# A change to a kernel

A Trainium2 kernel in raw Bass. Each change is traced through the code before it is run; then its result is given, and at the end why.

## The inputs

From the reference program:

~~~python
kernel_name = 'mk_adj_preln_d2_adj_256_10ca76'
~~~

The reference program's inputs, by name, type and shape:

~~~text
x: float32 [8, 2048, 256]
adj: int32 [2048, 2048]
L0_gnn_Wq: float32 [256, 256]
L0_gnn_bq: float32 [256]
L0_gnn_Wk: float32 [256, 256]
L0_gnn_bk: float32 [256]
L0_gnn_Wv: float32 [256, 256]
L0_gnn_bv: float32 [256]
L0_gnn_Wo: float32 [256, 256]
L0_gnn_bo: float32 [256]
L0_gnn_gamma: float32 [256]
L0_gnn_beta: float32 [256]
L1_gnn_W: float32 [4, 256, 64]
L1_gnn_a: float32 [4, 128]
~~~

## The kernel

This version passes the check below. Parts that the changes do not touch are left out, as marked.

~~~python
from contextlib import ExitStack
import concourse.bass as bass
from concourse import mybir
ALU = mybir.AluOpType
ACT = mybir.ActivationFunctionType
AX = mybir.AxisListType
F32 = mybir.dt.float32
F32R = mybir.dt.float32r
BF16 = mybir.dt.bfloat16
I32 = mybir.dt.int32
I8 = mybir.dt.int8
F8 = mybir.dt.float8e4
P = 128
F = 256
FH = F // P
N = 2048
NB = 8
H = 4
D = F // H
PAIRS = H // 2
BLK = N // P
TW = 512
T = N // TW
TB = TW // P
CHUNK = 256
KPC = CHUNK // P
CH = N // CHUNK
# ... lines 28 to 32 left out
SPC = PAIRS * KPC
STEPS = CH * SPC
HALF = STEPS // 2
CPH = CH // 2
BSTEPS = T * STEPS
GPH = CPH * PAIRS
NCONST = 10
LAG = 2
ES = 6
NS = GPH + 3
# ... lines 43 to 56 stand in the diff
    link(ins)
    dve.memset(eps_var, 0.0)
    for j in range(n):
        ins = dve.bn_aggr(mv[:, j, :], stats[:, j, :])
    link(ins)
def ln_rsqrt(dve, link, part, y, a, eps_var, mv):
    if part == 0:
        link(dve.tensor_scalar(eps_var, mv[:, :, 1], EPS, None, ALU.add))
        link(dve.tensor_scalar(y.bitcast(I32), eps_var.bitcast(I32), -0.5, MAGIC, ALU.mult, ALU.add))
    else:
        link(dve.scalar_tensor_tensor(out=a, in0=y, scalar=-0.5, in1=y, op0=ALU.mult, op1=ALU.mult))
        link(dve.tensor_tensor(a, a, eps_var, ALU.mult))
        link(dve.scalar_tensor_tensor(out=y, in0=a, scalar=1.5, in1=y, op0=ALU.add, op1=ALU.mult))
def linker(dve, chain, before, part=None):
    count = [0 if part is None else 2 + (2 + 3 * (part - 1) if part else 0)]
    def link(ins):
        count[0] += 1
        ins.then_inc(chain, 1)
        dve.wait_ge(chain, before + count[0])
    return link
def layer0(nc, mask, x, adjT, wqT, wkT, wvT, woT, bq, bk, bv, bo, gamma, beta, x1, nb):
    with ExitStack() as ctx:
        def sb(name, shape, dt=F32):
            return ctx.enter_context(nc.sbuf_tensor(name, shape, dt))
        def ps(name, shape, dt=F32):
# ... lines 82 to 88 stand in the diff
        ident = sb("ident", [P, P])
# ... lines 90 to 106 stand in the diff
        r_s = sb("r_s", [P, TW], F32R)
        ctxT = sb("ctxT", [P, PAIRS, TW])
        xr = sb("xr", [P, TB, F])
        hy = sb("hy", [P, TB, F])
# ... lines 111 to 116 left out
        psS = ps("psS", [P, 2, 2, TW])
        psN = ps("psN", [P, PAIRS, TW])
        psD = ps("psD", [P, TW])
        psM = ps("psM", [P, TW])
        const_in = sem("const_in")
        adj_in = [sem(f"adj_in{i}") for i in range(2)]
        mask_done = [sem(f"mask_done{i}") for i in range(2)]
# ... lines 124 to 146 stand in the diff
        num_done = sem("num_done")
        numcopy_done = sem("numcopy_done")
        sums_done = sem("sums_done")
        sums_read = sem("sums_read")
# ... lines 151 to 153 left out
        bcast_done = sem("bcast_done")
# ... lines 155 to 158 left out
        hr_done = sem("hr_done")
        hb_done = sem("hb_done")
        y_done = sem("y_done")
        yn_done = sem("yn_done")
        affine_chain = sem("affine_chain")
# ... lines 164 to 173 stand in the diff
        HALVES = 2 * T
        GROUPS = HALVES * GPH
        SUMS = T * (2 * GPH - PAIRS)
        def sums_until(half, i):
# ... lines 178 to 180 left out
        def place(s):
            return s % STEPS // SPC * KPC + s % KPC, s // KPC % PAIRS
        def chunk_sums_until(s):
            return s // SPC * KPC + s % KPC + 1
        def later_stage(s):
            half = s // HALF - 1
            tile, st = divmod(s - HALF, STEPS)
            if s >= BSTEPS + HALF - EARLY:
# ... lines 189 to 206 stand in the diff
                        sp.wait_ge(mask_done[k], t)
                    sp.dma_start(stage[k], adj_v[:, 8 * k:8 * k + 8, t * TW:(t + 1) * TW]).then_inc(adj_in[k], 16)
            def load_residual(b, t):
                sp.wait_ge(x1_out, b * (16 * T) + 16 * t + 16)
                sp.dma_start(xr[:, :, :], tile_of(x_v, b, t)).then_inc(xr_in, 16)
            def store(b, t):
                sp.wait_ge(o_done, b * T + t + 1)
# ... lines 214 to 241 stand in the diff
                for b in range(nb - 1):
                    batch(b, False)
            batch(nb - 1, True)
            sp.wait_ge(x1_out, nb * T * 16 + 16)
        @block.gpsimd
        def _(pool):
# ... lines 248 to 253 left out
            chain(pool.memset(ident[:, :], 0.0))
            pool.affine_select(out=ident[:, :], in_=ident[:, :], compare_op=ALU.not_equal, fill=1.0,
# ... lines 256 to 280 left out
            pool.wait_ge(const_in, 16 * NCONST)
            def step(b, s):
                half, ss, t, st = later_stage(s)
                i = ss - PICK_AT
                if half is not None and 0 <= i < GPH:
                    pair, slot = i % PAIRS, (half * GPH + i) % NS
                    if half % 2 == 0 and i < 2 * PAIRS:
                        if i >= PAIRS:
                            pool.wait_ge(norm_done, b * GROUPS + half * GPH + i + 1)
                            if half >= 2:
                                pool.wait_ge(oproj_done, b * (2 * T) + half)
                            pool.tensor_tensor(ctxT[:, pair, :], num[:, (slot - PAIRS) % NS, :], num[:, slot, :],
                                               ALU.add).then_inc(ctx_done, 1)
                    else:
                        pool.wait_ge(norm_done, b * GROUPS + half * GPH + i + 1)
                        before = (half, i - PAIRS) if i >= PAIRS else (half - 1, GPH + i - PAIRS)
                        pool.wait_ge(ctx_done, b * SUMS + sums_until(*before))
                        pool.tensor_tensor(ctxT[:, pair, :], ctxT[:, pair, :], num[:, slot, :], ALU.add)                            .then_inc(ctx_done, 1)
                if half is not None and half % 2 == 1 and ss == RES_AT + 2:
                    pool.wait_ge(hr_done, b * T + half // 2 + 1)
                    pool.tensor_tensor(hy[:, :, :], hy[:, :, :], b_o[:, None, :].to_broadcast([P, TB, F]),
                                       ALU.add).then_inc(hb_done, 1)
                if t is not None and st == LN_AT + 6:
                    pool.wait_ge(yn_done, b * T + t + 1)
                    pool.tensor_tensor(hy[:, :, :], hy[:, :, :], g_row[:, None, :].to_broadcast([P, TB, F]),
                                       ALU.mult).then_inc(affine_chain, 1)
                    pool.wait_ge(affine_chain, b * (2 * T) + 2 * t + 1)
                    pool.wait_ge(xr_in, b * (16 * T) + 16 * t + 16)
                    pool.tensor_tensor(hy[:, :, :], hy[:, :, :], xr[:, :, :], ALU.add).then_inc(affine_chain, 1)
                    pool.wait_ge(affine_chain, b * (2 * T) + 2 * t + 2)
# ... lines 311 to 365 stand in the diff
                    g = s // 2 - LAG
                    act.wait_ge(num_done, b * GROUPS + g + 1)
                    if g >= NS:
                        act.wait_ge(ctx_done, b * SUMS + sums_until((g - NS) // GPH, (g - NS) % GPH))
                    act.activation(num[:, g % NS, :], psN[:, g % PAIRS, :], ACT.Copy).then_inc(numcopy_done, 1)
                if half is not None and ss == SUMS_AT:
                    act.wait_ge(sums_done, b * (BSTEPS // 2) + (half + 1) * CPH * KPC)
                    if half >= 1:
                        act.wait_ge(r_done, b * HALVES + half)
                    act.activation(r_f[:, :], psD[:, :], ACT.Copy).then_inc(sums_read, 1)
                if half is not None and ss == SPLIT_AT:
                    act.wait_ge(inv_done, b * HALVES + half + 1)
                    if half >= 1:
                        act.wait_ge(bcast_done, b * GROUPS + half * GPH)
                    act.activation(r_s[:, :], r_f[:, :], ACT.Copy).then_inc(inv_hi_done, 1)
                if s < BSTEPS:
                    act.wait_ge(clip_done, b * BSTEPS + s + 1)
                    act.activation(e_sb[:, s % ES], e_sb[:, s % ES], ACT.Exp, scale=SCALE).then_inc(exp_done, 1)
                if half is not None and half % 2 == 1 and ss == RES_AT:
                    t = half // 2
# ... lines 386 to 475 stand in the diff
                if half is not None and 0 <= i < GPH:
                    slot = (half * GPH + i) % NS
                    dve.wait_ge(bcast_done, b * GROUPS + half * GPH + i + 1)
                    dve.wait_ge(numcopy_done, b * GROUPS + half * GPH + i + 1)
                    dve.tensor_tensor(num[:, slot, :], num[:, slot, :], psM[:, :], ALU.mult).then_inc(norm_done, 1)
            def step(b, s):
                half, ss, t, st = later_stage(s)
                if s % 2 == 0:
                    normalize(b, s)
                if t is not None and st in (PROJ_AT + 1, PROJ_AT + 3):
                    j = (st - PROJ_AT) // 2
                    dve.wait_ge(oproj_done, b * (2 * T) + 2 * t + j + 1)
                    dve.wait_ge(hb_done, b * T + t + 1)
                    dve.tensor_tensor(hy[:, 2 * j:2 * j + 2, :], psM[:, :].rearrange("p (a f) -> p a f", a=2),
                                      hy[:, 2 * j:2 * j + 2, :], ALU.add).then_inc(y_done, 1)
                if s < BSTEPS:
                    kb, _ = place(s)
                    cols = slice(s // STEPS * TW, (s // STEPS + 1) * TW)
                    if s >= ES:
                        dve.wait_ge(sums_done, b * (BSTEPS // 2) + chunk_sums_until(s - ES))
                    dve.wait_ge(scores_done, b * BSTEPS + s + 1)
                    dve.scalar_tensor_tensor(
                        out=e_sb[:, s % ES], in0=psS[:, s % 2], scalar=-CLIP_RAW,
                        in1=mask[:, kb, cols][:, None, :].to_broadcast([P, 2, TW]),
                        op0=ALU.max, op1=ALU.min).then_inc(clip_done, 1)
                if s % 2 == 1:
                    normalize(b, s)
                if half is not None and INV_AT <= ss < INV_AT + TB:
                    cols = slice((ss - INV_AT) * P, (ss - INV_AT + 1) * P)
                    if ss == INV_AT:
                        dve.wait_ge(sums_read, b * HALVES + half + 1)
                    ins = dve.reciprocal(r_f[:, cols], r_f[:, cols])
                    if ss == INV_AT + TB - 1:
                        ins.then_inc(inv_done, 1)
                if half is not None and ss == SPLIT_AT:
                    dve.wait_ge(inv_hi_done, b * HALVES + half + 1)
                    dve.scalar_tensor_tensor(out=r_s[:, :], in0=r_s[:, :].bitcast(F32), scalar=lo_rows[:, 0:1],
                                             in1=r_f[:, :], op0=ALU.mult, op1=ALU.add).then_inc(r_done, 1)
                if t is not None and LN_AT <= st < LN_AT + 6:
                    n = b * T + t
                    if st == LN_AT:
                        dve.wait_ge(y_done, 2 * n + 2)
                        ln_moments(dve, linker(dve, ln2_chain, n * LN), mv2, st2, var2[:, :], lambda j: hy[:, j, :], TB)
                    elif st < LN_AT + 5:
                        part = st - LN_AT - 1
                        ln_rsqrt(dve, linker(dve, ln2_chain, n * LN, part), part, rs2[:, :], tmp2[:, :], var2[:, :], mv2)
                    else:
                        for j in range(TB):
# ... lines 524 to 617 stand in the diff
                    return
                (kb, pair), g = place(u), u // KPC
                pe.wait_ge(exp_done, b * BSTEPS + u + 1)
                if u % KPC == 0 and g >= PAIRS:
                    pe.wait_ge(numcopy_done, b * GROUPS + g - 1)
                for i in range(2):
                    hd = 2 * pair + i
                    ins = pe.matmul(psN[64 * i:64 * i + 64, pair, :], v_sb[:, kb, hd * D:(hd + 1) * D],
                                    e_sb[:, u % ES, i, :], start=u % KPC == 0, stop=u % KPC == KPC - 1,
                                    skip_group_check=True)
                if u % KPC == KPC - 1:
                    ins.then_inc(num_done, 1)
            def denominators(b, u):
                if not 0 <= u < BSTEPS or place(u)[1] != PAIRS - 1:
                    return
                c = u // SPC % CPH
                first, last = u % HALF == KPC, u % HALF == HALF - 1
                if first and u >= HALF:
                    pe.wait_ge(sums_read, b * HALVES + u // HALF)
                for hd in range(H):
                    slot = (u - KPC * (PAIRS - 1 - hd // 2)) % ES
                    ins = pe.matmul(psD[32 * hd:32 * hd + 32, :], hot[:, c, :],
                                    e_sb[:, slot, hd % 2, :], start=first, stop=last,
                                    skip_group_check=True)
                ins.then_inc(sums_done, 1)
            def broadcast(b, s):
                half, ss, _, _ = later_stage(s)
                i = ss - PICK_AT
                if half is not None and 0 <= i < GPH:
                    n = half * GPH + i
                    if i == 0:
# ... lines 649 to 655 stand in the diff
                    j = (st - PROJ_AT) // 2
                    if j == 0:
                        pe.wait_ge(ctx_done, b * SUMS + sums_until(2 * t + 1, GPH - 1))
                    else:
                        pe.wait_ge(y_done, b * (2 * T) + 2 * t + 1)
                    for a in range(2):
                        col = (2 * j + a) * P
                        for pair in range(PAIRS):
                            ins = pe.matmul(psM[:, a * F:(a + 1) * F], ctxT[:, pair, col:col + P],
# ... lines 665 to 693 stand in the diff
KC = 4
KCH = BLK // KC
TT = 2
TH = T // TT
SW = TT * TW
# ... lines 699 to 706 left out
SIGN_LEAD = 10
# ... lines 708 to 721 left out
def layer1(nc, mask, x1, w, a1, a2, out, nb):
    with ExitStack() as ctx:
        def sb(name, shape, dt=F32):
            return ctx.enter_context(nc.sbuf_tensor(name, shape, dt))
        def ps(name, shape, dt=F32):
            return ctx.enter_context(nc.psum_tensor(name, shape, dt))
        def sem(name):
            return ctx.enter_context(nc.semaphore(name))
# ... lines 730 to 735 left out
        ident = sb("ident1", [P, P])
        xin = sb("xin1", [P, 2, TB, F])
        stats = sb("stats1", [P, TB, 6])
        mv = sb("mv1", [P, BLK, 2])
        var = sb("var1", [P, BLK])
        rs = sb("rs1", [P, BLK])
        tmp = sb("tmp1", [P, BLK])
        hT = sb("hT1", [P, FH, TW])
# ... lines 744 to 768 left out
        const_in = sem("const1_in")
# ... lines 770 to 774 left out
        x_in = [sem(f"x1_in{i}") for i in range(2)]
        ln_chain = sem("ln1_chain")
        h_done = sem("h1_done")
        tr_done = sem("tr1_done")
        hT_done = sem("hT1_done")
# ... lines 780 to 791 left out
        q_done = sem("q_done")
# ... lines 793 to 814 left out
        x_v = x1.rearrange("b (t j p) f -> b t p j f", p=P, j=TB)
        out_v = out.rearrange("b (t j p) f -> b t p j f", p=P, j=TB)
        def tile_of(v, b, t):
            return v[b:b + 1, t:t + 1].rearrange("o q p j f -> (o q p) j f")
# ... lines 819 to 832 left out
        def _(sp):
            def load_x(b, t):
                n = b * T + t
                if n >= 2:
                    sp.wait_ge(tr_done, n - 1)
                sp.dma_start(xin[:, t % 2], tile_of(x_v, b, t)).then_inc(x_in[t % 2], 16)
            def exchange_max(b):
                sp.wait_ge(mxp_done, b + 1)
# ... lines 841 to 860 left out
            def store(b, t):
                sp.wait_ge(fin_done, b * T + t + 1)
                sp.dma_start(tile_of(out_v, b, t), o_sb[:, TB * t:TB * t + TB, :]).then_inc(out_done[t], 16)
# ... lines 864 to 886 left out
        def _(pool):
            def mix(UN):
                b, u = divmod(UN, U)
                hd, t = divmod(u, T)
                r, blocks = red[:, UN % 2], slice(TB * t, TB * t + TB)
# ... lines 892 to 899 left out
            def divide(UN):
                b, u = divmod(UN, U)
                hd, t = divmod(u, T)
                r, blocks = red[:, UN % 2], slice(TB * t, TB * t + TB)
# ... lines 904 to 908 left out
            def finish(b, t):
                rows = slice(TB * t, TB * t + TB)
# ... lines 911 to 940 left out
        def _(act):
            def signs(n, part):
# ... lines 943 to 951 left out
                for k in (2 * part, 2 * part + 1):
                    ins = act.activation(ring_s[:, n % RING, k, :], eiB[:, V % 2, :], ACT.Sign,
                                         bias=ejb[:, b % 2, KC * c + k, hd:hd + 1])
# ... lines 955 to 963 left out
            for g in range(FIRST, LAST):
                n, part = divmod(g + SIGN_LEAD, 2)
# ... lines 966 to 1004 left out
        def _(dve):
# ... lines 1006 to 1041 left out
            def edge_terms(b):
# ... lines 1043 to 1046 left out
                rows = rs[:, :, None].to_broadcast([P, BLK, H])
# ... lines 1048 to 1119 left out
        def _(pe):
            def work(g):
# ... lines 1122 to 1128 left out
                for j in range(TB):
# ... lines 1130 to 1132 left out
                    for k in range(KC):
                        kb = KC * c + k
# ... lines 1135 to 1145 left out
            for g in range(FIRST, LAST):
# ... lines 1147 to 1160 left out
                for i in range(2):
                    for b, t in tile_at(g, WH_AT1[i]):
# ... lines 1163 to 1167 left out
                        for k in range(2):
                            nodes = slice((2 * i + k) * P, (2 * i + k + 1) * P)
# ... lines 1170 to 1180 left out
def build(nc, x, adjT, wqT, wkT, wvT, woT, bq, bk, bv, bo, gamma, beta, w, a1, a2, out):
    x1 = nc.dram_tensor("x_between", [NB, N, F], F32).ap()
# ... lines 1183 to 1208 left out
~~~

## The check

Each version is built for the chip and then run in the instruction-level simulator with its race detector on. The run must end, and the outputs must be finite and agree with the reference within bounds. A version can fail by a data race, a semaphore race, a deadlock, NaN or inf, wrong values, a read of memory that it has not written, or a refusal by the build. The simulator fills memory that was never written with NaN and refuses most reads of bytes that still belong to an earlier tile.

## Change 1, to the kernel above

~~~diff
--- before.py
+++ after.py
@@ -43,14 +43,13 @@
 LN = 13
 SUMS_AT, INV_AT, SPLIT_AT, PICK_AT, RES_AT = 2, 2, 6, 8, 8
 PROJ_AT, LN_AT = 2, 6
-QUERY_AT = (6, 9)
 EARLY = 2
 TAIL = HALF + LN_AT + 7 - EARLY
-STATS_AT = (-32, -16, 6, 11)
-H_AT = (-27, -11, 11, 16)
-TR_AT = (2, 7, 12, 17)
-Q_AT = 13
+STATS_AT = (-32, -25, -18, -11)
+H_AT = (-27, -20, -13, -6)
+K_AT = (1, 5, 9, 13)
 MASK_AT = 5
+GAP = 17
 def ln_moments(dve, link, mv, stats, eps_var, rows, n):
     for j in range(n):
         ins = dve.bn_stats(stats[:, j, :], rows(j))
@@ -82,7 +81,7 @@
             return ctx.enter_context(nc.psum_tensor(name, shape, dt))
         def sem(name):
             return ctx.enter_context(nc.semaphore(name))
-        w_s = sb("w_s", [P, 2, 3 * FH, F], F32R)
+        w_s = sb("w_s", [P, 3 * FH, F])
         w_o = sb("w_o", [P, FH, F])
         b_q, b_k = sb("b_q", [P, PAIRS]), sb("b_k", [P, PAIRS])
         b_v, b_o, g_row, be_row = (sb(n, [P, F]) for n in ("b_v", "b_o", "g_row", "be_row"))
@@ -90,17 +89,17 @@
         hot = sb("hot", [P, CPH, 32])
         lo_rows = sb("lo_rows", [P, 1])
         pick = sb("pick", [P, GPH, P], F32R)
-        xin = sb("xin", [P, 2, TB, F])
+        xin = sb("xin", [P, T, TB, F])
+        hT = sb("hT", [P, 2, FH, TW])
         qT = sb("qT", [P, PAIRS, N])
-        kS = sb("kS", [P, H, N], F32R)
+        kT = sb("kT", [P, PAIRS, N])
         v_sb = sb("v_sb", [P, BLK, F])
         stats = sb("stats", [P, TB, 6])
         mv = sb("mv", [P, TB, 2])
         var = sb("var", [P, TB])
-        rs = sb("rs", [P, BLK])
-        nmr = sb("nmr", [P, BLK])
+        rs = sb("rs", [P, 2, BLK])
+        nmr = sb("nmr", [P, 2, BLK])
         tmp = sb("tmp", [P, TB])
-        qM = sb("qM", [P, 2, 2, H, TW], F32R)
         e_sb = sb("e_sb", [P, ES, 2, TW])
         num = sb("num", [P, NS, TW])
         r_f = sb("r_f", [P, TW])
@@ -124,23 +123,18 @@
         ident_done = sem("ident_done")
         consts_done = sem("consts_done")
         pool_chain = sem("pool_chain")
-        x_in = [sem(f"x_in{i}") for i in range(2)]
+        x_in = [sem(f"x_in{i}") for i in range(T)]
         ln_chain, ln2_chain = sem("ln_chain"), sem("ln2_chain")
         stats_done = sem("stats_done")
         h_done = sem("h_done")
         tr_done = sem("tr_done")
-        w_hi_done, w_lo_done = sem("w_hi_done"), sem("w_lo_done")
-        hT_hi_done, hT_lo_done = sem("hT_hi_done"), sem("hT_lo_done")
-        qT_done = sem("qT_done")
+        hT_done = [sem(f"hT_done{c}") for c in range(FH)]
         kproj_done = sem("kproj_done")
-        khi_done = sem("khi_done")
-        klo_done = sem("klo_done")
+        k_done = sem("k_done")
         vproj_done = sem("vproj_done")
         v_done = sem("v_done")
         qproj_done = sem("qproj_done")
-        qhi_done = sem("qhi_done")
-        qlo_once = sem("qlo_once")
-        qlo_done = sem("qlo_done")
+        q_done = sem("q_done")
         scores_done = sem("scores_done")
         clip_done = sem("clip_done")
         exp_done = sem("exp_done")
@@ -164,10 +158,6 @@
         o_done = sem("o_done")
         x1_out = sem("x1_out")
         stage = [e_sb[:, 0:4, :, :].rearrange("p s a w -> p (s a) w").bitcast(I32), num[:, 0:8, :].bitcast(I32)]
-        w_f = v_sb[:, 0:3 * FH, :]
-        def hT(t, part, c=None):
-            halves = qM[:, 1, part, FH * (t % 2):FH * (t % 2) + FH, :]
-            return halves if c is None else halves[:, c, :]
         adj_v = adjT.rearrange("(k p) n -> p k n", p=P)
         x_v = x.rearrange("b (t j p) f -> b t p j f", p=P, j=TB)
         x1_v = x1.rearrange("b (t j p) f -> b t p j f", p=P, j=TB)
@@ -189,18 +179,19 @@
                 tile, st = T, s - (BSTEPS + HALF - EARLY)
             return (half if 0 <= half < HALVES else None, s % HALF,
                     tile - 1 if 1 <= tile <= T else None, st)
-        def next_query(s):
-            t = s // STEPS + 1
-            return (t if t < T and s % STEPS < HALF else None), s % STEPS
+        def turned(t):
+            return psN if t else psS[:, 0]
+        def turned_at(t):
+            return K_AT[t - 1] + 1 if t else 0
         def tile_of(v, b, t):
             return v[bass.ds(b, 1), t:t + 1].rearrange("o q p j f -> (o q p) j f")
         block = ctx.enter_context(nc.Block())
         @block.sync
         def _(sp):
-            def load_x(b, t, first=False):
-                if not (first and t < 2):
-                    sp.wait_ge(tr_done, b * T + t - 1)
-                sp.dma_start(xin[:, t % 2], tile_of(x_v, b, t)).then_inc(x_in[t % 2], 16)
+            def load_x(b, t):
+                if b:
+                    sp.wait_ge(tr_done, (b - 1) * T + t + 1)
+                sp.dma_start(xin[:, t], tile_of(x_v, b, t)).then_inc(x_in[t], 16)
             def load_adjacency(t):
                 for k in range(2):
                     if t >= 1:
@@ -214,28 +205,23 @@
                 sp.dma_start(tile_of(x1_v, b, t), hy[:, :, :]).then_inc(x1_out, 16)
             def batch(b, last):
                 if not last:
-                    load_x(b + 1, 0)
-                    load_x(b + 1, 1)
-                for t in range(T - 1):
+                    for t in range(T):
+                        load_x(b + 1, t)
+                for t in range(T):
                     load_residual(b, t)
                     store(b, t)
-                load_residual(b, T - 1)
-                if not last:
-                    load_x(b + 1, 2)
-                    load_x(b + 1, 3)
-                store(b, T - 1)
-            load_x(0, 0, True)
-            load_x(0, 1, True)
-            for dst, src in ((w_f[:, 0:2], wkT), (w_f[:, 2:4], wvT), (w_f[:, 4:6], wqT), (w_o[:, :, :], woT)):
+            load_x(0, 0)
+            load_x(0, 1)
+            for dst, src in ((w_s[:, 0:2], wkT), (w_s[:, 2:4], wvT), (w_s[:, 4:6], wqT), (w_o[:, :, :], woT)):
                 sp.dma_start(dst, src.rearrange("(c p) n -> p c n", p=P)).then_inc(const_in, 16)
             sp.dma_start(b_q[:, :], bq).then_inc(const_in, 16)
             sp.dma_start(b_k[:, :], bk).then_inc(const_in, 16)
             for dst, src in ((b_v, bv), (b_o, bo), (g_row, gamma), (be_row, beta)):
                 sp.dma_start(dst[:, :], src.partition_broadcast(P)).then_inc(const_in, 16)
             load_adjacency(0)
-            load_x(0, 2, True)
+            load_x(0, 2)
+            load_x(0, 3)
             load_adjacency(1)
-            load_x(0, 3, True)
             load_adjacency(2)
             load_adjacency(3)
             if nb > 1:
@@ -311,55 +297,30 @@
                     pool.tensor_tensor(hy[:, :, :], hy[:, :, :], be_row[:, None, :].to_broadcast([P, TB, F]),
                                        ALU.add).then_inc(o_done, 1)
             for b in range(nb):
-                for s in range(HALF, BSTEPS + TAIL):
-                    step(b, s)
+                for s in range(BSTEPS + (GAP if b + 1 < nb else TAIL)):
+                    if s >= HALF:
+                        step(b, s)
+                    if b and s < TAIL - GAP:
+                        step(b - 1, BSTEPS + GAP + s)
         @block.scalar
         def _(act):
-            def q_high(b, t, pair):
-                act.wait_ge(qT_done, b * (T * PAIRS) + t * PAIRS + pair + 1)
-                for i in range(2):
-                    rows = slice(64 * i, 64 * i + 64)
-                    for j in range(2):
-                        ins = act.activation(qM[64 * j:64 * j + 64, t % 2, 0, 2 * pair + i, :],
-                                             qT[rows, pair, t * TW:(t + 1) * TW], ACT.Copy)
-                ins.then_inc(qhi_done, 1)
-            def q_low_twice(b, t, pair):
-                act.wait_ge(qlo_once, b * (T * PAIRS) + t * PAIRS + pair + 1)
-                for i in range(2):
-                    rows, other = slice(64 * i, 64 * i + 64), slice(64 - 64 * i, 128 - 64 * i)
-                    hd = 2 * pair + i
-                    ins = act.activation(qM[other, t % 2, 1, hd, :], qM[rows, t % 2, 1, hd, :].bitcast(F32), ACT.Copy)
-                ins.then_inc(qlo_done, 1)
             def prepare(b, v):
                 for t in range(T):
                     if v == H_AT[t]:
                         act.wait_ge(stats_done, b * T + t + 1)
                         for j in range(TB):
                             n = TB * t + j
-                            ins = act.activation(xin[:, t % 2, j, :], xin[:, t % 2, j, :], ACT.Relu,
-                                                 bias=nmr[:, n:n + 1], scale=rs[:, n:n + 1])
+                            ins = act.activation(xin[:, t, j, :], xin[:, t, j, :], ACT.Relu,
+                                                 bias=nmr[:, b % 2, n:n + 1], scale=rs[:, b % 2, n:n + 1])
                         ins.then_inc(h_done, 1)
-                    if v == TR_AT[t] + 1:
+                    if v == turned_at(t):
                         act.wait_ge(tr_done, b * T + t + 1)
-                        act.activation(hT(t, 0), psS[:, 0, :, :], ACT.Copy).then_inc(hT_hi_done, 1)
-                    pair = v - TR_AT[t] - 2
-                    if 0 <= pair < PAIRS:
-                        act.wait_ge(kproj_done, b * (T * PAIRS) + t * PAIRS + pair + 1)
-                        for i in range(2):
-                            rows = slice(64 * i, 64 * i + 64)
-                            ins = act.activation(kS[rows, 2 * pair + i, t * TW:(t + 1) * TW],
-                                                 psS[rows, 1, pair, :], ACT.Identity,
-                                                 bias=b_k[rows, pair:pair + 1])
-                        ins.then_inc(khi_done, 1)
-                    pair = v - TR_AT[t] - 3
-                    if 0 <= pair < PAIRS:
-                        act.wait_ge(qproj_done, b * (T * PAIRS) + t * PAIRS + pair + 1)
-                        act.activation(qT[:, pair, t * TW:(t + 1) * TW], psS[:, 0, pair, :], ACT.Identity,
-                                       bias=b_q[:, pair:pair + 1]).then_inc(qT_done, 1)
-                if 0 <= v - Q_AT < PAIRS:
-                    q_high(b, 0, v - Q_AT)
-                if 0 <= v - Q_AT - 3 < PAIRS:
-                    q_low_twice(b, 0, v - Q_AT - 3)
+                        act.activation(hT[:, t % 2, 0, :], turned(t)[:, 0, :], ACT.Copy).then_inc(hT_done[0], 1)
+                    if v == K_AT[t] + 1:
+                        for pair in range(PAIRS):
+                            act.wait_ge(kproj_done, b * (T * PAIRS) + t * PAIRS + pair + 1)
+                            act.activation(kT[:, pair, t * TW:(t + 1) * TW], psS[:, 1, pair, :], ACT.Identity,
+                                           bias=b_k[:, pair:pair + 1]).then_inc(k_done, 1)
             def step(b, s):
                 half, ss, _, _ = later_stage(s)
                 if s >= 2 * LAG and s % 2 == 0 and s < BSTEPS + 2 * LAG:
@@ -386,90 +347,59 @@
                     act.wait_ge(xr_in, b * (16 * T) + 16 * t + 16)
                     for j in range(TB):
                         n = TB * t + j
-                        ins = act.activation(hy[:, j, :], xr[:, j, :], ACT.Relu, bias=nmr[:, n:n + 1],
-                                             scale=rs[:, n:n + 1])
+                        ins = act.activation(hy[:, j, :], xr[:, j, :], ACT.Relu, bias=nmr[:, b % 2, n:n + 1],
+                                             scale=rs[:, b % 2, n:n + 1])
                     ins.then_inc(hr_done, 1)
-                t, st = next_query(s)
-                if t is not None and st - 1 in QUERY_AT:
-                    q_high(b, t, QUERY_AT.index(st - 1))
-                if t is not None and st - 4 in QUERY_AT:
-                    q_low_twice(b, t, QUERY_AT.index(st - 4))
             for v in range(-STEPS, TAIL):
-                if v == TR_AT[0]:
+                if v == K_AT[0]:
                     act.wait_ge(const_in, 16 * NCONST)
-                    act.activation(w_s[:, 0], w_f, ACT.Copy).then_inc(w_hi_done, 1)
                 prepare(0, v)
-                if v - MASK_AT in TR_AT:
-                    t = TR_AT.index(v - MASK_AT)
+                if v - MASK_AT in K_AT:
+                    t = K_AT.index(v - MASK_AT)
                     act.wait_ge(adj_in[1], 16 * (t + 1))
                     act.activation(mask[:, 8:16, t * TW:(t + 1) * TW], stage[1], ACT.Copy,
                                    bias=-CLIP_RAW, scale=2 * CLIP_RAW).then_inc(mask_done[1], 1)
             act.wait_ge(mask_done[0], T)
             act.wait_ge(mask_done[1], T)
-            if nb > 1:
-                for b in range(nb - 1):
-                    for s in range(BSTEPS + TAIL):
-                        step(b, s)
+            for b in range(nb):
+                for s in range(BSTEPS + (GAP if b + 1 < nb else TAIL)):
+                    step(b, s)
+                    if b and s < TAIL - GAP:
+                        step(b - 1, BSTEPS + GAP + s)
+                    if b + 1 < nb:
                         prepare(b + 1, s - BSTEPS)
-            for s in range(BSTEPS + TAIL):
-                step(nb - 1, s)
         @block.vector
         def _(dve):
-            def q_low(b, t, pair, i):
-                if i == 0:
-                    dve.wait_ge(qhi_done, b * (T * PAIRS) + t * PAIRS + pair + 1)
-                rows = slice(64 * i, 64 * i + 64)
-                hd = 2 * pair + i
-                ins = dve.scalar_tensor_tensor(
-                    out=qM[rows, t % 2, 1, hd, :], in0=qT[rows, pair, t * TW:(t + 1) * TW],
-                    scalar=0.0, in1=qM[rows, t % 2, 0, hd, :].bitcast(F32), op0=ALU.add, op1=ALU.subtract)
-                if i == 1:
-                    ins.then_inc(qlo_once, 1)
-            def prepare(b, v, first):
+            def prepare(b, v):
                 for t in range(T):
                     blocks = slice(TB * t, TB * t + TB)
                     if v == STATS_AT[t]:
-                        dve.wait_ge(x_in[t % 2], b * (8 * T) + 16 * (t // 2) + 16)
+                        dve.wait_ge(x_in[t], 16 * (b + 1))
                         ln_moments(dve, linker(dve, ln_chain, (b * T + t) * LN), mv, stats, var[:, :],
-                                   lambda j: xin[:, t % 2, j, :], TB)
+                                   lambda j: xin[:, t, j, :], TB)
                     part = v - STATS_AT[t] - 1
                     if 0 <= part < 4:
-                        if part == 0 and t == T - 1 and not first:
-                            dve.wait_ge(hr_done, b * T)
-                        ln_rsqrt(dve, linker(dve, ln_chain, (b * T + t) * LN, part), part, rs[:, blocks], tmp[:, :],
-                                 var[:, :], mv)
+                        ln_rsqrt(dve, linker(dve, ln_chain, (b * T + t) * LN, part), part, rs[:, b % 2, blocks],
+                                 tmp[:, :], var[:, :], mv)
                     if part == 3:
-                        dve.scalar_tensor_tensor(out=nmr[:, blocks], in0=mv[:, :, 0], scalar=-1.0, in1=rs[:, blocks],
-                                                 op0=ALU.mult, op1=ALU.mult).then_inc(stats_done, 1)
-                    if v == TR_AT[t] + 1:
-                        dve.wait_ge(hT_hi_done, b * T + t + 1)
-                        dve.scalar_tensor_tensor(out=hT(t, 1), in0=psS[:, 0, :, :], scalar=0.0,
-                                                 in1=hT(t, 0).bitcast(F32), op0=ALU.add, op1=ALU.subtract)\
-                           .then_inc(hT_lo_done, 1)
-                    pair = v - TR_AT[t] - 2
-                    if 0 <= pair < PAIRS:
-                        dve.wait_ge(khi_done, b * (T * PAIRS) + t * PAIRS + pair + 1)
-                        for i in range(2):
-                            rows = slice(64 * i, 64 * i + 64)
-                            other = slice(64 - 64 * i, 128 - 64 * i)
-                            cols = slice(t * TW, (t + 1) * TW)
-                            ins = dve.scalar_tensor_tensor(
-                                out=kS[other, 2 * pair + i, cols], in0=psS[rows, 1, pair, :],
-                                scalar=b_k[rows, pair:pair + 1],
-                                in1=kS[rows, 2 * pair + i, cols].bitcast(F32),
-                                op0=ALU.add, op1=ALU.subtract)
-                        ins.then_inc(klo_done, 1)
-                    j = v - TR_AT[t] - 4
+                        dve.scalar_tensor_tensor(out=nmr[:, b % 2, blocks], in0=mv[:, :, 0], scalar=-1.0,
+                                                 in1=rs[:, b % 2, blocks], op0=ALU.mult, op1=ALU.mult)\
+                           .then_inc(stats_done, 1)
+                    if v == turned_at(t):
+                        dve.wait_ge(tr_done, b * T + t + 1)
+                        dve.tensor_copy(hT[:, t % 2, 1, :], turned(t)[:, 1, :]).then_inc(hT_done[1], 1)
+                    if v == K_AT[t] + 2:
+                        for pair in range(PAIRS):
+                            dve.wait_ge(qproj_done, b * (T * PAIRS) + t * PAIRS + pair + 1)
+                            dve.tensor_scalar(qT[:, pair, t * TW:(t + 1) * TW], psS[:, 0, pair, :],
+                                              b_q[:, pair:pair + 1], None, ALU.add).then_inc(q_done, 1)
+                    j = v - K_AT[t] - 3
                     if 0 <= j < TB // 2:
                         n = TB * t + 2 * j
                         dve.wait_ge(vproj_done, b * (BLK // 2) + n // 2 + 1)
                         dve.tensor_tensor(v_sb[:, n:n + 2, :],
-                                          psN[:, j, :].rearrange("p (a f) -> p a f", a=2),
+                                          psS[:, 1, j, :].rearrange("p (a f) -> p a f", a=2),
                                           b_v[:, None, :].to_broadcast([P, 2, F]), ALU.add).then_inc(v_done, 1)
-                pair = v - Q_AT - 1
-                if 0 <= pair < PAIRS:
-                    for i in range(2):
-                        q_low(b, 0, pair, i)
             def normalize(b, s):
                 half, ss, _, _ = later_stage(s)
                 i = ss - PICK_AT
@@ -524,94 +454,85 @@
                             ins = dve.tensor_scalar(hy[:, j, :], hy[:, j, :], mv2[:, j, 0:1], rs2[:, j:j + 1],
                                                     ALU.subtract, ALU.mult)
                         ins.then_inc(yn_done, 1)
-                t, st = next_query(s)
-                for pair in range(PAIRS):
-                    for i in range(2):
-                        if t is not None and st == QUERY_AT[pair] + 2 + i:
-                            q_low(b, t, pair, i)
             for v in range(-STEPS, TAIL):
-                if v == TR_AT[0]:
-                    dve.wait_ge(w_hi_done, 1)
-                    dve.scalar_tensor_tensor(out=w_s[:, 1], in0=w_f, scalar=0.0, in1=w_s[:, 0].bitcast(F32),
-                                             op0=ALU.add, op1=ALU.subtract).then_inc(w_lo_done, 1)
-                prepare(0, v, True)
-                if v - MASK_AT in TR_AT:
-                    t = TR_AT.index(v - MASK_AT)
+                if v == K_AT[0]:
+                    dve.wait_ge(const_in, 16 * NCONST)
+                prepare(0, v)
+                if v - MASK_AT in K_AT:
+                    t = K_AT.index(v - MASK_AT)
                     dve.wait_ge(adj_in[0], 16 * (t + 1))
                     dve.tensor_scalar(mask[:, 0:8, t * TW:(t + 1) * TW], stage[0], 2 * CLIP_RAW, -CLIP_RAW,
                                       ALU.mult, ALU.add).then_inc(mask_done[0], 1)
             dve.wait_ge(consts_done, 1)
             dve.wait_ge(mask_done[0], T)
             dve.wait_ge(mask_done[1], T)
-            if nb > 1:
-                for b in range(nb - 1):
-                    for s in range(BSTEPS + TAIL):
-                        step(b, s)
-                        prepare(b + 1, s - BSTEPS, False)
-            for s in range(BSTEPS + TAIL):
-                step(nb - 1, s)
+            for b in range(nb):
+                for s in range(BSTEPS + (GAP if b + 1 < nb else TAIL)):
+                    step(b, s)
+                    if b and s < TAIL - GAP:
+                        step(b - 1, BSTEPS + GAP + s)
+                    if b + 1 < nb:
+                        prepare(b + 1, s - BSTEPS)
         @block.tensor
         def _(pe):
             def product(out, left, right):
-                terms = [(c, i, j) for c in range(FH) for i in range(2) for j in range(2)]
-                for n, (c, i, j) in enumerate(terms):
-                    ins = pe.matmul(out, left(i, c), right(j, c), start=n == 0, stop=n == len(terms) - 1)
+                for c in range(FH):
+                    ins = pe.matmul(out, left(c), right(c), start=c == 0, stop=c == FH - 1)
                 return ins
+            def turn(b, t, first):
+                pe.wait_ge(h_done, b * T + t + 1)
+                if t == 0 and not first:
+                    pe.wait_ge(clip_done, b * BSTEPS - 1)
+                if t == 1 and not first:
+                    pe.wait_ge(numcopy_done, b * GROUPS)
+                for c in range(FH):
+                    for j in range(TB):
+                        ins = pe.transpose(turned(t)[:, c, j * P:(j + 1) * P], xin[:, t, j, c * P:(c + 1) * P], ident[:, :])
+                ins.then_inc(tr_done, 1)
             def prepare(b, v, first):
+                n = b * (T * PAIRS)
                 for t in range(T):
-                    cols = slice(t * TW, (t + 1) * TW)
-                    if v == TR_AT[t]:
-                        pe.wait_ge(h_done, b * T + t + 1)
-                        if t:
-                            pe.wait_ge(qT_done, b * (T * PAIRS) + t * PAIRS)
-                        elif not first:
+                    if v == K_AT[t]:
+                        for c in range(FH):
+                            pe.wait_ge(hT_done[c], b * T + t + 1)
+                        if t == 0 and not first:
                             pe.wait_ge(clip_done, b * BSTEPS)
-                        for c in range(FH):
-                            for j in range(TB):
-                                ins = pe.transpose(psS[:, 0, c, j * P:(j + 1) * P],
-                                                   xin[:, t % 2, j, c * P:(c + 1) * P], ident[:, :])
-                        ins.then_inc(tr_done, 1)
-                    pair = v - TR_AT[t] - 1
-                    if 0 <= pair < PAIRS:
-                        if pair == 0:
-                            pe.wait_ge(hT_lo_done, b * T + t + 1)
-                        if t:
-                            pe.wait_ge(klo_done, b * (T * PAIRS) + (t - 1) * PAIRS + pair + 1)
-                        product(psS[:, 1, pair, :], lambda i, c: w_s[:, i, c, pair * P:(pair + 1) * P],
-                                lambda i, c: hT(t, i, c)).then_inc(kproj_done, 1)
-                    pair = v - TR_AT[t] - 2
-                    if 0 <= pair < PAIRS:
-                        product(psS[:, 0, pair, :], lambda i, c: w_s[:, i, 2 * FH + c, pair * P:(pair + 1) * P],
-                                lambda i, c: hT(t, i, c)).then_inc(qproj_done, 1)
-                    j = v - TR_AT[t] - 3
+                        for pair in range(PAIRS):
+                            if t:
+                                pe.wait_ge(v_done, n + (t - 1) * PAIRS + pair + 1)
+                            product(psS[:, 1, pair, :], lambda c: w_s[:, c, pair * P:(pair + 1) * P],
+                                    lambda c: hT[:, t % 2, c, :]).then_inc(kproj_done, 1)
+                        if t + 1 < T:
+                            turn(b, t + 1, first)
+                    if v == K_AT[t] + 1:
+                        for pair in range(PAIRS):
+                            if t:
+                                pe.wait_ge(q_done, n + (t - 1) * PAIRS + pair + 1)
+                            product(psS[:, 0, pair, :], lambda c: w_s[:, 2 * FH + c, pair * P:(pair + 1) * P],
+                                    lambda c: hT[:, t % 2, c, :]).then_inc(qproj_done, 1)
+                    j = v - K_AT[t] - 2
                     if 0 <= j < TB // 2:
-                        n = TB * t + 2 * j
-                        if t:
-                            pe.wait_ge(v_done, b * (BLK // 2) + n // 2 - 1)
-                        elif not first:
-                            pe.wait_ge(numcopy_done, b * GROUPS)
+                        pe.wait_ge(k_done, n + t * PAIRS + j + 1)
                         for a in range(2):
                             nodes = slice((2 * j + a) * P, (2 * j + a + 1) * P)
-                            ins = product(psN[:, j, a * F:(a + 1) * F], lambda i, c: hT(t, i, c)[:, nodes],
-                                          lambda i, c: w_s[:, i, FH + c, :])
+                            ins = product(psS[:, 1, j, a * F:(a + 1) * F], lambda c: hT[:, t % 2, c, nodes],
+                                          lambda c: w_s[:, FH + c, :])
                         ins.then_inc(vproj_done, 1)
-                if v == TAIL - 1:
-                    pe.wait_ge(qT_done, b * (T * PAIRS) + T * PAIRS)
-                    pe.wait_ge(klo_done, b * (T * PAIRS) + T * PAIRS)
-                    pe.wait_ge(v_done, b * (BLK // 2) + BLK // 2)
             def scores(b, s):
                 if s >= BSTEPS:
                     return
                 t, (kb, pair) = s // STEPS, place(s)
                 if s >= 2:
                     pe.wait_ge(clip_done, b * BSTEPS + s - 1)
-                if s % STEPS in (0, KPC):
-                    pe.wait_ge(qlo_done, b * (T * PAIRS) + t * PAIRS + pair + 1)
+                if s == 0:
+                    pe.wait_ge(k_done, (b + 1) * (T * PAIRS))
+                    pe.wait_ge(q_done, (b + 1) * (T * PAIRS))
+                if s == 1:
+                    pe.wait_ge(v_done, (b + 1) * (BLK // 2))
                 for i in range(2):
-                    hd = 2 * pair + i
-                    for part in range(2):
-                        ins = pe.matmul(psS[:, s % 2, i, :], kS[:, hd, kb * P:(kb + 1) * P],
-                                        qM[:, t % 2, part, hd, :], start=part == 0, stop=part == 1)
+                    rows = slice(64 * i, 64 * i + 64)
+                    ins = pe.matmul(psS[:, s % 2, i, :], kT[rows, pair, kb * P:(kb + 1) * P],
+                                    qT[rows, pair, t * TW:(t + 1) * TW], start=True, stop=True)
                 ins.then_inc(scores_done, 1)
             def numerators(b, u):
                 if not 0 <= u < BSTEPS:
@@ -649,7 +570,8 @@
                         pe.wait_ge(r_done, b * HALVES + half + 1)
                     else:
                         pe.wait_ge(norm_done, b * GROUPS + n)
-                    pe.matmul(psM[:, :], pick[:, i, :], r_s[:, :], start=True, stop=True).then_inc(bcast_done, 1)
+                    rows = slice(64 * (i % PAIRS), 64 * (i % PAIRS) + 64)
+                    pe.matmul(psM[:, :], pick[rows, i, :], r_s[rows, :], start=True, stop=True).then_inc(bcast_done, 1)
             def project(b, s):
                 _, _, t, st = later_stage(s)
                 if t is not None and st in (PROJ_AT, PROJ_AT + 2):
@@ -665,29 +587,36 @@
                                             w_o[:, pair, :], start=pair == 0, stop=pair == PAIRS - 1)
                     ins.then_inc(oproj_done, 1)
             def step(b, s):
+                if s > BSTEPS:
+                    project(b, s)
+                    broadcast(b, s)
+                    return
                 if s % 2:
                     return
+                if s == BSTEPS and b + 1 < nb:
+                    turn(b + 1, 0, False)
                 project(b, s)
                 broadcast(b, s)
                 scores(b, s)
                 scores(b, s + 1)
-                broadcast(b, s + 1)
+                if s < BSTEPS:
+                    broadcast(b, s + 1)
                 for of in (numerators, denominators):
                     of(b, s - LAG)
                     of(b, s + 1 - LAG)
             pe.wait_ge(ident_done, 1)
-            for v in range(TAIL):
-                if v == TR_AT[0] + 1:
-                    pe.wait_ge(w_lo_done, 1)
+            turn(0, 0, True)
+            pe.wait_ge(const_in, 16 * NCONST)
+            for v in range(GAP):
                 prepare(0, v, True)
             pe.wait_ge(consts_done, 1)
-            if nb > 1:
-                for b in range(nb - 1):
-                    for s in range(BSTEPS + TAIL):
-                        step(b, s)
+            for b in range(nb):
+                for s in range(BSTEPS + (GAP if b + 1 < nb else TAIL)):
+                    step(b, s)
+                    if b and s < TAIL - GAP:
+                        step(b - 1, BSTEPS + GAP + s)
+                    if b + 1 < nb:
                         prepare(b + 1, s - BSTEPS, False)
-            for s in range(BSTEPS + TAIL):
-                step(nb - 1, s)
 W1 = D + 2
 XW = D + 1
 PARTS = 3
~~~

### Trace

1. Hunks in order.
 - Constants: QUERY_AT, TR_AT and Q_AT go; STATS_AT and H_AT move before v=0; K_AT=(1,5,9,13) and GAP=17 arrive.
 - Buffers: w_s becomes one fp32 copy, xin has T slots, hT is new, kT replaces kS, rs/nmr gain a b%2 slot, qM goes.
 - Semaphores: x_in[T], hT_done[2], k_done and q_done replace the hi/lo set; the w_f and hT aliases go.
 - Helpers: turned(t) is psS[:,0] or psN; turned_at gives the copy step.
 - SP: load_x waits on the previous batch's tr_done; the order of loads changes.
 - Pool, ACT, DVE, PE: the last TAIL-GAP steps of batch b-1 run inside batch b.
 - ACT/DVE prepare: hT copies, k on ACT, q and v on DVE, v now through psS[:,1].
 - PE: turn, single-pass product, prepare, scores on 64-row halves; broadcast uses 64 rows of pick and r_s; step is restructured.

2. Constants by hand. CH=8, KPC=2, SPC=4, STEPS=32, HALF=16, BSTEPS=128, GPH=8, GROUPS=64, NS=11, TAIL=16+6+7-2=27, GAP=17, TB=4, BLK=16. SBUF change per partition: w_s -6144, xin +8192, hT +8192, kS to kT -16384, qM -32768, rs/nmr +128. That shrinks, so space closes.

3. Are the SP loads ordered? `load_x(b + 1, t)` waits for tr_done of b*T+t+1, the transpose that last reads xin[:, t]. DVE waits `x_in[t], 16 * (b + 1)`, with one DMA per slot per batch. Each semaphore has one load in flight, so the count is unambiguous.

4. First prepare on PE. turn(0,0) fills psS[:,0] (two banks) after h_done 1. At v=0 ACT copies bank c=0 and DVE bank c=1, after tr_done; different banks, no collision. At v=1 PE waits both hT_done for 1, then writes k into psS[:,1,pair], then turn(0,1) into psN. At v=2, q goes to psS[:,0], whose transposed data was already copied out: the hT_done waits at v=1 close that.

5. Can hT[:,0] be overwritten for t=2 while tile 0 is still read? The copy waits tr_done 3, incremented by turn(0,2) at v=5, issued after tile 0's k, q and v products (v=1..4). MATMULs complete in program order, as the Trainium skill's TensorE page states, so the increment covers those reads. psN for t=2 follows the hT_done waits for tile 1 at v=5. Both hold.

6. psS[:,1] is used by k and then v. The v product waits `k_done, n + t * PAIRS + j + 1`; the next k product waits `v_done, n + (t - 1) * PAIRS + pair + 1`. For t=1, pair=1 this needs 2, and DVE's j=1 of tile 0 gives 2. The q bank waits q_done likewise. These orders are sound in the middle trips.

7. Scores operands: kT[rows, pair, 128 columns] and qT[rows, pair, 512 columns] share start partition 0 or 64, and the two heads write different banks psS[:, s%2, i]. fp32 SBUF inputs, PSUM output, 512 columns: legal. Before s=0 all k and q are waited for; before s=1, which overwrites psS[:,1], PE waits `v_done, (b + 1) * (BLK // 2)`.

8. Broadcast: denominators place head hd at rows 32*hd, so pair i%2 occupies rows 64*pair..+63, the slice taken. The fill of pick is left out; nothing printed contradicts this.

9. Tail overlap. later_stage(144) gives tile 4, st 2 and so t=3; the second projection is at 146, run as step(0,146) beside batch 1's s=1. Batch 1's first broadcast is at s=24, on the same PE queue after that projection, with r_done coming from DVE after its psM reads. hy is next written at s=40. Steps 145..154 cover the old range up to TAIL-1=154. No group is dropped by the split of step.

10. Batch change, PE. At s=128 turn(1,0) waits clip_done 127, which covers s=126, the last use of psS[:,0]. At v=1, kproj waits clip_done 128 and turn(1,1) waits numcopy_done 64; ACT makes the last copy at s=130, before its prepare v=2, and needs nothing later from PE. No cycle there.

11. Does prepare for batches after the first reach its last v? The batch loops of ACT, DVE and PE call `prepare(b + 1, s - BSTEPS)` inside `range(BSTEPS + (GAP if b + 1 < nb else TAIL))`, so s ends at 144 and v ends at 16.
 - PE: `j = v - K_AT[t] - 2`, with t=3 gives v=15 (j=0) and v=16 (j=1). Covered.
 - ACT: k of t=3 is at v=14. Covered.
 - DVE: q at v=15, covered. For v, `j = v - K_AT[t] - 3` with t=3 gives j=0 at v=16 and j=1 at v=17. v=17 is never reached.

12. Does another loop supply v=17? For batch 0 the DVE loop is `range(-STEPS, TAIL)`, reaching v=26, so v_done becomes 8 there. For batch 1 the next iteration of b runs step(1,s), step(0,145+s) and prepare(2, s-128) only; prepare(1,17) is not called anywhere. Batch 1 therefore contributes 7 increments: tiles 0..2 give 6, tile 3 gives one. v_done stops at 15.

13. Consequence. PE at batch 1, s=0 calls scores(1,0), whose k_done and q_done need 16 each: both have 2 per tile times 4 tiles times 2 batches = 16, so it passes. Then scores(1,1) does `pe.wait_ge(v_done, (b + 1) * (BLK // 2))`, that is 16, against 15. DVE's next v_done increment would come from prepare(2, ...) at v=4, s=132 of batch 1, and before that DVE must pass `scores_done` for s=1, which PE has not issued. PE and DVE wait on each other for ever. It needs nb of at least 2; the call in build is left out, but NB=8 and x_between is [NB, N, F].

14. Could something fail earlier? Batch 0's prepare, scores and bank reuse closed in steps 4 to 7, and the batch change in steps 9 and 10. The missing add would also leave v_sb blocks 14 and 15 stale, but the wait stops PE before any numerator reads them.

15. Forecast: a hang, certain on every schedule, at PE's wait for v_done 16 in batch 1. The DVE loop ends one step short (v=16 where v=17 is needed). A wrong result is only hypothetical behind it, and no earlier race was found.

Verdict before the run: it deadlocks (chance of passing: 4 in 100).

### Result

The version deadlocked.

~~~text
DeadlockException: Deadlock detected!
simulate(): machine quiescent with 55 timeline(s) still parked — deadlock:
  core 0 I-103: parked on SemWait { wait: SyncWait { sync_type: semaphore, id: 145, ant_name: Some("o_done"), wait_mode: sem_ge_imm, wait_value: Some(4), wait_reg: None }, receive_overhead_ns: 0 }
  core 0 I-15896: parked on SemWait { wait: SyncWait { sync_type: semaphore, id: 122, ant_name: Some("v_done"), wait_mode: sem_ge_imm, wait_value: Some(16), wait_reg: None }, receive_overhead_ns: 29 }
  core 0 I-2732: parked on SemWait { wait: SyncWait { sync_type: semaphore, id: 126, ant_name: Some("clip_done"), wait_mode: sem_ge_imm, wait_value: Some(130), wait_reg: None }, receive_overhead_ns: 8 }
[cut]
~~~

## Trying a fix

Steps 11 to 13 found it: `prepare` for batch 1 ends at v=16, so DVE skips the add at v=17. The message's `v_done` wait for 16 is PE's in `scores(1, 1)`, against 15; `clip_done` 130 (ACT) and `o_done` 4 (SP) follow from it. The list is cut. `GAP` must be 18.

~~~diff
--- before.py
+++ after.py
@@ -50,5 +50,5 @@
 K_AT = (1, 5, 9, 13)
 MASK_AT = 5
-GAP = 17
+GAP = 18
 def ln_moments(dve, link, mv, stats, eps_var, rows, n):
     for j in range(n):
~~~

With `GAP` at 18, s ends at 145 and v at 17, so each batch gives eight `v_done` increments. All engines share the split: `step(b - 1, 146 + s)` for s below 9 still ends at 154. PE issues the projection of 144 before the batch change, and DVE reads it at 145. No buffer grows. The remaining risk is a race in later batch changes that the hang hid; traced orders there hold, so a pass is likely. Chance of passing: 88 in 100.

The patched version passed the check.

The split by `GAP` is in the loops of Pool, ACT, DVE and PE, not in those of all engines: SP's `batch` has none. The run confirms that the hang is gone and that nothing it hid fails the check; the patched version was not run on a chip. The patch cures the fault: v=17 runs and the wait stays. It gives up one overlapped step, since `TAIL - GAP` falls from 10 to 9. Another place to mend is DVE's `prepare`, with both value adds of tile 3 placed by v=16.

## Why change 1 failed

The rule comes from the code: every awaited increment must be issued. Before the change, the batch loops of ACT, DVE and PE ran through `range(BSTEPS + TAIL)`, so v reached 26, while the last value add of tile 3 fell at 17 + 5 = 22.

A chip would hang too; the Trainium skill's page on debugging hangs lists unsatisfiable semaphore waits as a cause. No chip run is shown (not run).

The trace in hindsight. The forecast was right, and steps 11 to 13 decided it.

Step 9 is false in "the old range up to TAIL-1=154": TAIL-1 is 26, and BSTEPS+TAIL-1 is 154. The range 145..154 itself is right for the failing version.

Step 13 rested on nb, whose call is left out; the wait for 16 settles that a second batch runs. Step 8 rested on the left-out fill of `pick`; the stop does not settle it, but the patched version keeps that broadcast and passes. Step 14's stale blocks 14 and 15 are gone there, because v=17 runs.

To carry over. When a software-pipelined loop is cut to a shorter overlap, compute for each engine the last step at which its prologue work falls and compare it with the loop's end, for the later batches as well as the first. Here the first batch used a longer range and hid the missing step.
